# A change to a kernel

A Trainium2 kernel in Tile. Each change is traced through the code before it is run; then its result is given, and at the end why.

## The inputs

From the reference program:

~~~python
kernel_name = 'mk_gnn_resnorm_d1_gnn_r8_42d599'
_drawn_inputs = setup_inputs
def setup_inputs(seed: int=0):
    np.random.seed(seed)
    _w = jnp.asarray
    def _rec_inputs():
        import jax
        import jax.numpy as jnp
        _gk = jax.random.key(seed)
        x = -0.000202 + 1 * jax.random.normal(jax.random.fold_in(_gk, 1), (6250, 128), jnp.float32)
        src = jax.random.randint(jax.random.fold_in(_gk, 2), (100000,), 0, 6250, jnp.int32)
        dst = jnp.minimum((6250 * jax.random.uniform(jax.random.fold_in(_gk, 3), (100000,)) ** 2.0).astype(jnp.int32), 49999)
        _o = jnp.argsort(dst, stable=True)
        src = src[_o]
        dst = dst[_o]
        return (x, src, dst)
    x, src, dst = _rec_inputs()
    def _L0_gnn_setup():
        import jax, jax.numpy as jnp
        import numpy as np
        N_NODES = 6250
        N_EDGES = 100000
        NODE_DIM = 128
        HIDDEN = 256
        def _glorot(key, shape):
            fan_in, fan_out = (shape[0], shape[1])
            lim = np.sqrt(6.0 / (fan_in + fan_out)).astype(np.float32)
            return jax.random.uniform(key, shape, jnp.float32, -lim, lim)
        key = jax.random.key(seed)
        ks = jax.random.split(key, 12)
        node_features = jax.random.normal(ks[0], (N_NODES, NODE_DIM), jnp.float32)
        edge_index = jax.random.randint(ks[1], (2, N_EDGES), 0, N_NODES, jnp.int64)
        return {'node_features': node_features, 'edge_index': edge_index, 'Wm1': _glorot(ks[2], (2 * NODE_DIM, HIDDEN)), 'bm1': jnp.zeros((HIDDEN,), jnp.float32), 'Wm2': _glorot(ks[3], (HIDDEN, HIDDEN)), 'bm2': jnp.zeros((HIDDEN,), jnp.float32), 'Wm3': _glorot(ks[4], (HIDDEN, NODE_DIM)), 'bm3': jnp.zeros((NODE_DIM,), jnp.float32), 'Wn1': _glorot(ks[5], (2 * NODE_DIM, HIDDEN)), 'bn1': jnp.zeros((HIDDEN,), jnp.float32), 'Wn2': _glorot(ks[6], (HIDDEN, NODE_DIM)), 'bn2': jnp.zeros((NODE_DIM,), jnp.float32)}
    _L0_gnn_all = _L0_gnn_setup()
    _L0_gnn_in = {k: v for k, v in _L0_gnn_all.items() if k in ('Wm1', 'bm1', 'Wm2', 'bm2', 'Wm3', 'bm3', 'Wn1', 'bn1', 'Wn2', 'bn2')}
    del _L0_gnn_all
    return {'x': x, 'src': src, 'dst': dst, 'L0_gnn_Wm1': _L0_gnn_in['Wm1'], 'L0_gnn_bm1': _L0_gnn_in['bm1'], 'L0_gnn_Wm2': _L0_gnn_in['Wm2'], 'L0_gnn_bm2': _L0_gnn_in['bm2'], 'L0_gnn_Wm3': _L0_gnn_in['Wm3'], 'L0_gnn_bm3': _L0_gnn_in['bm3'], 'L0_gnn_Wn1': _L0_gnn_in['Wn1'], 'L0_gnn_bn1': _L0_gnn_in['bn1'], 'L0_gnn_Wn2': _L0_gnn_in['Wn2'], 'L0_gnn_bn2': _L0_gnn_in['bn2']}
def setup_inputs(seed=0):
    import zlib
    import numpy as np
    out = dict(_drawn_inputs(seed))
    spreads = {'L0_gnn_bm1': (0.0, 0.79),
     'L0_gnn_bm2': (0.0, 0.382),
     'L0_gnn_bm3': (0.0, 0.382),
     'L0_gnn_bn1': (0.0, 0.1),
     'L0_gnn_bn2': (0.0, 0.1)}
    factors = {}
    for name, (base, spread) in spreads.items():
        noise = np.random.default_rng([zlib.crc32(name.encode()), seed]).standard_normal(out[name].shape)
        drawn = base * np.exp(spread * noise) if base else spread * noise
        out[name] = jnp.asarray(drawn.astype(out[name].dtype))
    for name, factor in factors.items():
        out[name] = (out[name] * factor).astype(out[name].dtype)
    return out
~~~

## The kernel

This version passes the check below.

~~~python
from contextlib import ExitStack
import concourse.bass as bass
import concourse.tile as tile
from concourse import mybir
from concourse.bass import ds
from concourse.masks import make_identity
from concourse._compat import with_exitstack
F32 = mybir.dt.float32
F32R = mybir.dt.float32r
I32 = mybir.dt.int32
AF = mybir.ActivationFunctionType
ALU = mybir.AluOpType
AX = mybir.AxisListType
ENG = mybir.EngineType
PSUM = bass.MemoryType.PSUM
DRAM = bass.MemoryType.DRAM
P = 128
EPS = 1e-5
NONE = 16384
WN = 32
WB = 64
@with_exitstack
def kernel_body(
    ctx: ExitStack,
    tc: tile.TileContext,
    x: bass.AP,
    src: bass.AP,
    dst: bass.AP,
    wm1: bass.AP,
    bm1: bass.AP,
    wm2: bass.AP,
    bm2: bass.AP,
    wm3: bass.AP,
    bm3: bass.AP,
    wn1: bass.AP,
    bn1: bass.AP,
    wn2: bass.AP,
    bn2: bass.AP,
    out: bass.AP,
):
    nc = tc.nc
    N, D = x.shape
    E = src.shape[0]
    H = wm1.shape[1]
    HC = H // P
    GT = 4
    NW = 2
    WE = 2 * P
    GE = GT * P
    NG = -(-E // GE)
    NGF = E // GE
    LAST = E - NGF * GE
    LT = -(-LAST // P)
    NT = -(-N // P)
    NTF = N // P
    NPAD = -(-(N - 1 + WB) // 16) * 16
    R = NG // 2
    assert D == P and HC == 2 and NG == NGF + 1 and NG == 2 * R and R <= P
    assert LT == 2 and N < NONE and NT * P < NPAD and WB == 2 * WN
    const = ctx.enter_context(tc.tile_pool(name="const", bufs=1))
    dram = ctx.enter_context(tc.tile_pool(name="dram", bufs=1, space=DRAM))
    srcT = const.tile([P, NG, GT], I32, name="srcT")
    dloc = const.tile([P, NG, GT], F32, name="dloc")
    pbase = const.tile([P, NG, NW], F32, name="pbase")
    tilei = const.tile([1, NG * GT], I32, name="tilei")
    basei = const.tile([1, NG * NW], I32, name="basei")
    morei = const.tile([1, NG], I32, name="morei")
    groups_i = const.tile([1, 1], I32, name="groups_i")
    x_sb = const.tile([P, NT, D], F32, name="x_sb")
    xT = const.tile([P, NT * P], F32, name="xT")
    acc = const.tile([P, HC + 1, NPAD], F32, name="acc")
    atab = dram.tile([NT * P, H], F32, name="atab")
    btab = dram.tile([NPAD, H], F32, name="btab")
    rtab = dram.tile([NT * P], F32, name="rtab")
    ident = const.tile([P, P], F32, name="ident")
    make_identity(nc, ident)
    ones = const.tile([P, P], F32, name="ones")
    nc.vector.memset(ones, 1.0)
    iota_n = const.tile([P, 1, WN], F32, name="iota_n")
    nc.gpsimd.iota(iota_n, pattern=[[0, 1], [1, WN]], base=0, channel_multiplier=0,
                   allow_small_or_imprecise_dtypes=True)
    iota_p = const.tile([P, 1], F32, name="iota_p")
    for k in range(2):
        nc.gpsimd.iota(iota_p[k * WB:(k + 1) * WB, :], pattern=[[0, 1]], base=0,
                       channel_multiplier=1, allow_small_or_imprecise_dtypes=True)
    eps = const.tile([P, 1], F32, name="eps")
    nc.vector.memset(eps, EPS)
    def load_rows(eng, t, edges):
        row = 2 * GE
        full = E // row // 16 * 16
        eng.dma_start(t[:full, :], edges[: full * row].rearrange("(r e) -> r e", e=row))
        for r in range(full, R):
            n = min(row, E - r * row)
            eng.dma_start(t[r:r + 1, :n], edges[r * row:r * row + n].rearrange("(r e) -> r e", r=1))
    w1 = const.tile([P, 2, H], F32, name="w1")
    w2 = const.tile([P, HC, H], F32, name="w2")
    w3 = const.tile([P, HC, D], F32, name="w3")
    b1 = const.tile([P, HC], F32, name="b1")
    b2 = const.tile([P, HC], F32, name="b2")
    nb2 = const.tile([P, 1, H], F32, name="nb2")
    b3 = const.tile([P, 1], F32, name="b3")
    b23 = const.tile([P, 1], F32, name="b23")
    bu1 = const.tile([P, HC], F32, name="bu1")
    bu2 = const.tile([P, 1, D], F32, name="bu2")
    edge = ExitStack()
    ld = edge.enter_context(tc.tile_pool(name="ld", bufs=4, side="right"))
    with tc.tile_pool(name="prep", bufs=1) as prep, tc.tile_pool(
        name="brow", bufs=4
    ) as brow, tc.tile_pool(name="pp", bufs=4, space=PSUM) as pp, tc.tile_pool(
        name="pb", bufs=3, space=PSUM
    ) as pb:
        src_i = prep.tile([R, 2 * GE], I32, name="src_i")
        dst_i = prep.tile([R, 2 * GE], I32, name="dst_i", tag="dst_i")
        tail = E // (2 * GE) // 16 * 16
        nc.vector.memset(src_i[tail:, :], 0)
        nc.vector.memset(dst_i[tail:, :], NONE)
        with tc.high_priority():
            nc.scalar.dma_start(w1, wm1.rearrange("(k p) h -> p k h", p=P))
            load_rows(nc.scalar, dst_i, dst)
            load_rows(nc.gpsimd, src_i, src)
            with nc.allow_non_contiguous_dma(reason="a bias, one value a partition"):
                nc.gpsimd.dma_start(b1, bm1.rearrange("(c p) -> p c", p=P))
                nc.gpsimd.dma_start(b2, bm2.rearrange("(c p) -> p c", p=P))
                nc.gpsimd.dma_start(b3, bm3.rearrange("(c p) -> p c", p=P))
                nc.gpsimd.dma_start(bu1, bn1.rearrange("(c p) -> p c", p=P))
            nc.gpsimd.dma_start(nb2[:, 0, :], bm2.rearrange("(o h) -> o h", o=1).to_broadcast([P, H]))
            nc.gpsimd.dma_start(bu2[:, 0, :], bn2.rearrange("(o h) -> o h", o=1).to_broadcast([P, D]))
            t = 0
            for n in (2, 2, 4, 8, 8, 8, 8, 8):
                n = min(n, NTF - t)
                nc.sync.dma_start(
                    x_sb[:, t:t + n, :],
                    x[t * P:(t + n) * P, :].rearrange("(t p) d -> p t d", p=P),
                )
                t += n
            assert t == NTF
            nc.sync.dma_start(x_sb[:N - NTF * P, NTF, :], x[NTF * P:, :])
        nc.sync.dma_start(w2, wm2.rearrange("(k p) h -> p k h", p=P))
        nc.sync.dma_start(w3, wm3.rearrange("(k p) h -> p k h", p=P))
        nc.vector.memset(xT[:, N:], 0.0)
        PIECE = NPAD // 8
        for c in range(HC + 1):
            for k in range(8):
                nc.gpsimd.memset(acc[:, c, k * PIECE:(k + 1) * PIECE], 0.0)
        nc.sync.dma_start(btab[NT * P:, :], acc[:NPAD - NT * P, 0, :H])
        src_f = src_i.bitcast(F32).rearrange("r (s e) -> r s e", s=2)
        dst_f = prep.tile([R, 2, GE], F32, name="dst_f")
        nc.vector.tensor_copy(dst_f.rearrange("r s e -> r (s e)"), dst_i)
        nc.vector.tensor_copy(src_f.rearrange("r s e -> r (s e)"), src_i)
        RT, RP = 2 * GT, 2 * NW
        RW = RT + RP + 2
        lm = prep.tile([R, RW, 1], F32, name="lm")
        least = lm[:, :RT, 0]
        pairs = lm[:, RT:RT + RP, 0]
        most = prep.tile([R, RT], F32, name="most")
        real = prep.tile([R, 2, GE], F32, name="real", tag="dst_i")
        nc.vector.tensor_reduce(least, dst_f.rearrange("r s (j e) -> r (s j) e", j=GT), AX.X, ALU.min)
        nc.vector.tensor_scalar_min(least, least, float(N - 1))
        halves = [lm[:, k:RT:2, 0] for k in range(2)]
        nc.vector.tensor_tensor(pairs, halves[0], halves[1], op=ALU.min)
        for half in halves:
            nc.vector.scalar_tensor_tensor(half, pairs, float(WB - WN), half, op0=ALU.add, op1=ALU.min)
        nc.vector.scalar_tensor_tensor(real, dst_f, float(N), dst_f, op0=ALU.is_lt, op1=ALU.mult)
        nc.vector.tensor_reduce(most, real.rearrange("r s (j e) -> r (s j) e", j=GT), AX.X, ALU.max)
        span_i = prep.tile([R, RT], I32, name="span_i")
        nc.vector.tensor_tensor(most, most, least, op=ALU.max)
        nc.vector.tensor_sub(span_i, most, least)
        nc.vector.tensor_scalar(span_i, span_i, 5, None, op0=ALU.logical_shift_right)
        more = prep.tile([R, RT], F32, name="more")
        nc.vector.tensor_copy(more, span_i)
        nc.vector.tensor_reduce(lm[:, RT + RP:, 0], more.rearrange("r (s j) -> r s j", s=2), AX.X, ALU.max)
        order = ExitStack()
        order.enter_context(tc.manual_schedule(engines={ENG.PE}))
        FIRST = 12
        def table(t0, m, k, tab, eng):
            bt = brow.tile([P, 4, H], F32, name="bt")
            for i in range(0, m, 2):
                n = min(2, m - i)
                pbt = pb.tile([P, 2, H], F32, name="pbt")
                for a in range(n):
                    nc.tensor.matmul(pbt[:, a, :], xT[:, (t0 + i + a) * P:(t0 + i + a + 1) * P], w1[:, k, :],
                                     start=True, stop=True)
                if (t0 >= FIRST or k == 1) and (t0 + i) // 2 % 3:
                    nc.vector.tensor_copy(bt[:, i:i + n], pbt[:, :n])
                else:
                    nc.scalar.copy(bt[:, i:i + n], pbt[:, :n])
            eng.dma_start(tab[t0 * P:(t0 + m) * P, :].rearrange("(t p) h -> p t h", p=P), bt[:, :m, :])
        def turn(t0):
            m = min(4, NT - t0)
            pt = pp.tile([P, 4, P], F32, name="pt", tag="pp")
            for i in range(m):
                n = min(P, N - (t0 + i) * P)
                nc.tensor.transpose(pt[:, i, :n], x_sb[:n, t0 + i, :], ident[:n, :n])
            w = min(m * P, N - t0 * P)
            nc.scalar.copy(xT[:, t0 * P:t0 * P + w], pt.rearrange("p i n -> p (i n)")[:, :w])
        def a_rows(t0):
            if t0 + 4 < NT:
                turn(t0 + 4)
            table(t0, min(4, NT - t0), 0, atab, nc.sync)
        turn(0)
        for t0 in range(0, FIRST, 4):
            a_rows(t0)
        def spread_out(k, n):
            diag = prep.tile([R, GT, R], F32, name="diag", bufs=2)
            nc.vector.tensor_tensor(diag[:, :n], ident[:R, :R].rearrange("p (o r) -> p o r", o=1).to_broadcast([R, n, R]),
                                    lm[:, k:k + n].to_broadcast([R, n, R]), op=ALU.mult)
            spread = pp.tile([P, GT, R], F32, name="spread", tag="pp")
            nc.tensor.matmul(spread[:, :n], ones[:R, :], diag[:, :n], start=True, stop=True)
            return spread[:, :n]
        base = prep.tile([P, R, RT], F32, name="base")
        for k in range(2):
            spread = spread_out(k * GT, GT)
            nc.vector.tensor_copy(base[:, :, k * GT:(k + 1) * GT], spread.rearrange("p w r -> p r w"))
        nc.vector.tensor_copy(tilei, base[0:1].rearrange("p r w -> p (r w)"))
        spread = spread_out(RT, RP)
        nc.vector.tensor_copy(basei.rearrange("p (r w) -> p r w", w=RP), spread[0:1].rearrange("p w r -> p r w"))
        nc.vector.tensor_scalar(pbase.rearrange("p (r s) w -> p r (s w)", s=2), spread.rearrange("p w r -> p r w"),
                                iota_p, None, op0=ALU.add)
        spread = spread_out(RT + RP, 2)
        more_w = prep.tile([1, NG], F32, name="more_w")
        nc.vector.tensor_copy(more_w.rearrange("p (r w) -> p r w", w=2), spread[0:1].rearrange("p w r -> p r w"))
        nc.vector.tensor_copy(morei, more_w)
        most_more = prep.tile([1, 1], F32, name="most_more")
        nc.vector.tensor_reduce(most_more, more_w[:, :NGF], AX.X, ALU.max)
        nc.vector.tensor_scalar(groups_i, most_more, 1.0, float(NGF), op0=ALU.min, op1=ALU.mult)
        for s in range(2):
            ps = pp.tile([P, GT, R], F32, name="ps", tag="pp")
            pd = pp.tile([P, GT, R], F32, name="pd", tag="pp")
            for j in range(GT):
                nc.tensor.transpose(pd[:, j, :], dst_f[:, s, j * P:(j + 1) * P], ident[:R, :R])
                nc.tensor.transpose(ps[:, j, :], src_f[:, s, j * P:(j + 1) * P], ident[:R, :R])
            nc.vector.tensor_copy(
                srcT.rearrange("p (r s) j -> p s j r", s=2)[:, s], ps)
            nc.vector.tensor_sub(
                dloc.rearrange("p (r s) j -> p s j r", s=2)[:, s], pd,
                base[:, :, s * GT:(s + 1) * GT].rearrange("p r j -> p j r"))
        for t0 in range(FIRST, NT, 4):
            a_rows(t0)
        pb3 = pp.tile([P, 1], F32, name="pb3", tag="pp")
        for c in range(HC):
            nc.tensor.matmul(pb3, w3[:, c, :], b2[:, c:c + 1], start=(c == 0), stop=(c == HC - 1))
        nc.vector.tensor_add(b23, b3, pb3)
        nc.vector.tensor_scalar(nb2, nb2, -1.0, None, op0=ALU.mult)
        for t0 in range(0, NT, 4):
            table(t0, min(4, NT - t0), 1, btab, nc.scalar)
    dst_row = dst.rearrange("(o e) -> o e", o=1)
    late = ctx.enter_context(tc.tile_pool(name="late", bufs=1))
    wu1 = late.tile([P, 2, H], F32, name="wu1")
    wu2 = late.tile([P, HC, D], F32, name="wu2")
    nc.sync.dma_start(wu1, wn1.rearrange("(k p) h -> p k h", p=P))
    nc.sync.dma_start(wu2, wn2.rearrange("(k p) h -> p k h", p=P))
    with edge, tc.tile_pool(name="wk", bufs=2) as wk, tc.tile_pool(
        name="p1", bufs=4, space=PSUM
    ) as p1, tc.tile_pool(name="p2", bufs=2, space=PSUM) as p2, tc.tile_pool(
        name="pa", bufs=1, space=PSUM
    ) as pa, tc.tile_pool(name="pt", bufs=1, space=PSUM) as ptp:
        NH2 = 3
        h2s = [wk.tile([P, GT, H + 1], F32, name=f"h2_{i}", bufs=1) for i in range(NH2)]
        for t in h2s:
            nc.vector.memset(t[:, :, H:], 1.0)
        def fetch(g, idx, nt, firsts):
            ag = ld.tile([P, GT, H], F32, name="ag")
            for j in range(nt):
                nc.gpsimd.indirect_dma_start(
                    out=ag[:, j, :], out_offset=None, in_=atab[:, :],
                    in_offset=bass.IndirectOffsetOnAxis(ap=idx[:, j:j + 1], axis=0))
            db = ld.tile([P, GE], I32, name="db", bufs=3)
            if nt < GT:
                nc.vector.memset(db, NONE)
                nc.sync.dma_start(db[:, :LAST], dst_row[:, ds(g * GE, LAST)].to_broadcast([P, LAST]))
            else:
                nc.sync.dma_start(db, dst_row[:, ds(g * GE, GE)].to_broadcast([P, GE]))
            bw = ld.tile([P, NW, H], F32, name="bw", bufs=3)
            for w, first in enumerate(firsts):
                for k in range(2):
                    nc.sync.dma_start(bw[k * WB:(k + 1) * WB, w, :], btab[ds(first, WB), :])
            return ag, db, bw
        def hot(got, pb_cols, dl, nt):
            ag, db, bw = got
            nw = nt // 2
            bs = wk.tile([P, NW, H], F32R, name="bs")
            nc.scalar.copy(bs[:, :nw], bw[:, :nw])
            nc.vector.tensor_sub(bs[WB:, :nw], bw[WB:, :nw], bs[WB:, :nw].bitcast(F32))
            oht = wk.tile([P, GE], F32R, name="oht")
            for w in range(nw):
                edges = slice(w * WE, (w + 1) * WE)
                nc.vector.tensor_scalar(oht[:, edges], db[:, edges], pb_cols[:, w:w + 1], None, op0=ALU.is_equal)
            oh = wk.tile([P, GT, WN], F32, name="oh", bufs=3)
            nc.vector.tensor_tensor(oh[:, :nt, :], iota_n.to_broadcast([P, nt, WN]),
                                    dl.rearrange("p (j o) -> p j o", o=1).to_broadcast([P, nt, WN]),
                                    op=ALU.is_equal)
            return bs, oht, oh
        def first_layer(ag, bs, oht, nt):
            ne = nt * P
            phs = [p1.tile([P, GE], F32, name="ph") for _ in range(HC)]
            for c in range(HC):
                for j in range(nt):
                    nc.tensor.matmul(phs[c][:, j * P:(j + 1) * P], ag[:, j, c * P:(c + 1) * P], ident,
                                     is_transpose=True, start=(j == 0), stop=False,
                                     skip_group_check=True)
            for w in range(nt // 2):
                edges = slice(w * WE, (w + 1) * WE)
                for c in range(HC):
                    nc.tensor.matmul(phs[c][:, edges], bs[:, w, c * P:(c + 1) * P], oht[:, edges],
                                     start=False, stop=True, skip_group_check=True)
            h1 = wk.tile([P, HC, GE], F32, name="h1")
            for c in range(HC):
                nc.scalar.activation(h1[:, c, :ne], phs[c][:, :ne], AF.Relu, bias=b1[:, c:c + 1])
            return h1
        def second_layer(h1, h2, nt):
            for j0 in range(0, nt, 2):
                ph2 = p2.tile([P, 2, H], F32, name="ph2")
                for a in range(2):
                    for c in range(HC):
                        nc.tensor.matmul(ph2[:, a, :], h1[:, c, (j0 + a) * P:(j0 + a + 1) * P],
                                         w2[:, c, :], start=(c == 0), stop=(c == HC - 1))
                nc.vector.tensor_tensor(h2[:, j0:j0 + 2, :H], ph2, nb2.to_broadcast([P, 2, H]), op=ALU.max)
        def sums(oh, h2, nt):
            n = nt * WN
            pg = pa.tile([P, H + 1], F32, name="pg")
            for j in range(nt):
                nc.tensor.matmul(pg[j * WN:(j + 1) * WN, :], oh[:, j, :], h2[:, j, :],
                                 start=True, stop=True, skip_group_check=True)
            part = wk.tile([P, H + 1], F32, name="part")
            nc.scalar.copy(part[:n, :], pg[:n, :])
            return part
        def add_up(part, firsts, nt):
            n = nt * WN
            pt = ptp.tile([P, HC + 1, P], F32, name="pt")
            for c in range(HC + 1):
                rows = part[:n, c * P:(c + 1) * P] if c < HC else part[:n, H:].to_broadcast([n, P])
                nc.tensor.matmul(pt[:, c, :n], rows, ident[:n, :n], is_transpose=True,
                                 start=True, stop=True, skip_group_check=True)
            for j, first in enumerate(firsts):
                window = acc[:, :, ds(first, WN)]
                nc.vector.tensor_add(window, window, pt[:, :, j * WN:(j + 1) * WN])
        def load_bases(ap, n, engine):
            return [nc.values_load(
                ap[:, k:k + 1], engines=(engine,), min_val=0, max_val=N - 1,
                skip_runtime_bounds_check_because="the least of a window's destinations, or that "
                "and further windows, held to the nodes") for k in range(n)]
        x2 = x_sb
        def double(t):
            n = min(P, N - t * P)
            nc.vector.scalar_tensor_tensor(x2[:n, t, :], x_sb[:n, t, :], 2.0, bu2[:n, 0, :],
                                           op0=ALU.mult, op1=ALU.add)
        ahead = 2
        st = {}
        for i in range(NG + ahead + 2):
            if 4 <= i < 4 + NT:
                double(i - 4)
            if i < NG:
                nt = GT if i < NGF else LT
                firsts = load_bases(basei[0:1, i * NW:(i + 1) * NW], nt // 2, ENG.SP)
                st[i] = dict(nt=nt, got=fetch(i, srcT[:, i, :], nt, firsts))
            if True:
                g = i - ahead
                if 0 <= g < NG:
                    s = st[g]
                    bs, oht, s["oh"] = hot(s["got"], pbase[:, g, :], dloc[:, g, :s["nt"]], s["nt"])
                    s["firsts"] = load_bases(tilei[0:1, g * GT:(g + 1) * GT], s["nt"], ENG.DVE)
                    s["h1"] = first_layer(s["got"][0], bs, oht, s["nt"])
                k = g - 2
                if 0 <= k < NG:
                    s = st[k]
                    s["part"] = sums(s["oh"], s["h2"], s["nt"])
                m = g - 1
                if 0 <= m < NG:
                    s = st[m]
                    s["h2"] = h2s[m % NH2]
                    second_layer(s["h1"], s["h2"], s["nt"])
                if 0 <= k < NG:
                    s = st.pop(k)
                    add_up(s["part"], s["firsts"], s["nt"])
        order.close()
        def further(g, nt):
            more = nc.values_load(
                morei[0:1, ds(g, 1)], min_val=0, max_val=(N - 1) // WN,
                skip_runtime_bounds_check_because="the difference of two nodes over 32")
            with tc.For_i(0, more, 1):
                for t, by in ((basei[0:1, ds(g * NW, NW)], float(WN)), (tilei[0:1, ds(g * GT, GT)], float(WN)),
                              (pbase[:, ds(g, 1), :], float(WN)), (dloc[:, ds(g, 1), :], -float(WN))):
                    nc.vector.tensor_scalar(t, t, by, None, op0=ALU.add)
                idx = wk.tile([P, GT], I32, name="idx")
                nc.vector.tensor_copy(idx, srcT[:, ds(g, 1), :].rearrange("p o j -> p (o j)"))
                pbc = wk.tile([P, NW], F32, name="pbc")
                nc.vector.tensor_copy(pbc, pbase[:, ds(g, 1), :].rearrange("p o w -> p (o w)"))
                dl = wk.tile([P, GT], F32, name="dl")
                nc.vector.tensor_copy(dl, dloc[:, ds(g, 1), :].rearrange("p o j -> p (o j)"))
                bi = wk.tile([1, NW], I32, name="bi")
                nc.vector.tensor_scalar_min(bi, basei[0:1, ds(g * NW, NW)], float(N - 1))
                ti = wk.tile([1, GT], I32, name="ti")
                nc.vector.tensor_scalar_min(ti, tilei[0:1, ds(g * GT, GT)], float(N - 1))
                got = fetch(g, idx, nt, load_bases(bi, nt // 2, ENG.SP))
                bs, oht, oh = hot(got, pbc, dl[:, :nt], nt)
                h1 = first_layer(got[0], bs, oht, nt)
                second_layer(h1, h2s[0], nt)
                add_up(sums(oh, h2s[0], nt), load_bases(ti, nt, ENG.DVE), nt)
        groups = nc.values_load(
            groups_i[0:1, 0:1], min_val=0, max_val=NGF,
            skip_runtime_bounds_check_because="0 or the number of groups, by its computation")
        with tc.For_i(0, groups, 1) as g:
            further(g, GT)
        further(NGF, LT)
    NB = 4 * P
    with tc.tile_pool(name="nd", bufs=2) as nd, tc.tile_pool(name="nr", bufs=1) as nr, tc.tile_pool(
        name="pm", bufs=2, space=PSUM
    ) as pm, tc.tile_pool(name="pu", bufs=4, space=PSUM) as pu, tc.tile_pool(
        name="po", bufs=2, space=PSUM
    ) as po:
        NC = NT * P // P
        rcol = nr.tile([P, NC], F32, name="rcol")
        nc.sync.dma_start(rcol, acc[0:1, HC, :NT * P].rearrange("o (p n) -> o p n", n=NC))
        nc.vector.tensor_scalar_max(rcol, rcol, 1.0)
        nc.vector.reciprocal(rcol, rcol)
        nc.sync.dma_start(rtab.rearrange("(p n) -> p n", n=NC), rcol)
        rrow = rtab.rearrange("(o n) -> o n", o=1)
        for n0 in range(0, N, NB):
            w = min(NB, N - n0)
            nodes = slice(n0, n0 + w)
            rc = nd.tile([P, NB], F32, name="rc", bufs=4)
            nc.sync.dma_start(rc[:, :w], rrow[:, nodes].to_broadcast([P, w]))
            some = nd.tile([P, NB], F32, name="some")
            nc.vector.tensor_scalar_min(some[:, :w], acc[:, HC, nodes], 1.0)
            mean = nd.tile([P, HC, NB], F32, name="mean")
            for c in range(HC):
                nc.vector.tensor_mul(mean[:, c, :w], acc[:, c, nodes], rc[:, :w])
            puts = []
            for c in range(HC):
                put = pu.tile([P, NB], F32, name="put")
                nc.tensor.matmul(put[:, :w], wu1[:, 0, c * P:(c + 1) * P], xT[:, nodes], start=True, stop=False)
                puts.append(put)
            pmt = pm.tile([P, NB], F32, name="pmt")
            for c in range(HC):
                nc.tensor.matmul(pmt[:, :w], w3[:, c, :], mean[:, c, :w], start=(c == 0), stop=(c == HC - 1))
            agg = some
            nc.vector.scalar_tensor_tensor(agg[:, :w], some[:, :w], b23, pmt[:, :w],
                                           op0=ALU.mult, op1=ALU.add)
            u = nd.tile([P, HC, NB], F32, name="u")
            for c in range(HC):
                nc.tensor.matmul(puts[c][:, :w], wu1[:, 1, c * P:(c + 1) * P], agg[:, :w], start=False, stop=True)
                nc.scalar.activation(u[:, c, :w], puts[c][:, :w], AF.Relu, bias=bu1[:, c:c + 1])
            k = -(-w // P)
            r = min(P, w)
            t0 = n0 // P
            pot = po.tile([P, 4, D], F32, name="pot")
            for i in range(k):
                for c in range(HC):
                    nc.tensor.matmul(pot[:r, i, :], u[:, c, i * P:i * P + r], wu2[:, c, :],
                                     start=(c == 0), stop=(c == HC - 1))
            y = nd.tile([P, 4, D], F32, name="y")
            nc.vector.tensor_add(y[:r, :k, :], x2[:r, t0:t0 + k, :], pot[:r, :k, :])
            st = nd.tile([P, 4, 6], F32, name="st")
            mv = nd.tile([P, 4, 2], F32, name="mv")
            for i in range(k):
                nc.vector.bn_stats(st[:r, i, :], y[:r, i, :])
                nc.vector.bn_aggr(mv[:r, i, :], st[:r, i, :])
            sd = nd.tile([P, 4], F32, name="sd")
            nc.scalar.activation(sd[:r, :k], mv[:r, :k, 1], AF.Sqrt, bias=eps[:r])
            rs = nd.tile([P, 4], F32, name="rs")
            nc.vector.reciprocal(rs[:r, :k], sd[:r, :k])
            sh = nd.tile([P, 4], F32, name="sh")
            nc.vector.scalar_tensor_tensor(sh[:r, :k], mv[:r, :k, 0], -1.0, rs[:r, :k],
                                           op0=ALU.mult, op1=ALU.mult)
            o = nd.tile([P, 4, D], F32, name="o")
            for i in range(k):
                nc.scalar.activation(o[:r, i, :], y[:r, i, :], AF.Identity, bias=sh[:r, i:i + 1],
                                     scale=rs[:r, i:i + 1])
            if r == P:
                nc.sync.dma_start(out[nodes, :].rearrange("(t p) d -> p t d", p=P), o[:, :k, :])
            else:
                nc.sync.dma_start(out[nodes, :], o[:r, 0, :])
_INS = ['x', 'src', 'dst', 'L0_gnn_Wm1', 'L0_gnn_bm1', 'L0_gnn_Wm2', 'L0_gnn_bm2', 'L0_gnn_Wm3',
        'L0_gnn_bm3', 'L0_gnn_Wn1', 'L0_gnn_bn1', 'L0_gnn_Wn2', 'L0_gnn_bn2']
_OUTS = [((6250, 128), 'float32')]
def kernel(**inputs):
    import numpy as _np
    import concourse.bacc as _bacc
    import concourse.tile as _tile
    from concourse import mybir as _mybir
    from concourse.bass_utils import run_bass_kernel_spmd as _run
    nc = _bacc.Bacc("TRN2", target_bir_lowering=False, num_devices=1)
    arrays, args = {}, []
    for name in _INS:
        a = _np.ascontiguousarray(inputs[name])
        arrays[f"in_{name}_dram"] = a
        args.append(nc.dram_tensor(f"in_{name}_dram", a.shape, _mybir.dt.from_np(a.dtype), kind="ExternalInput").ap())
    for i, (shape, dtype) in enumerate(_OUTS):
        dt = _mybir.dt.from_np(_np.dtype(dtype))
        args.append(nc.dram_tensor(f"out_{i}_dram", shape, dt, kind="ExternalOutput").ap())
    with _tile.TileContext(nc) as tc:
        kernel_body(tc, *args)
    r = _run(nc, [arrays], core_ids=[0])
    got = tuple(r.results[0][f"out_{i}_dram"] for i in range(len(_OUTS)))
    return got[0]
~~~

## The check

Each version is built for the chip and then run in the instruction-level simulator with its race detector on. The run must end, and the outputs must be finite and agree with the reference within bounds. A version can fail by a data race, a semaphore race, a deadlock, NaN or inf, wrong values, a read of memory that it has not written, or a refusal by the build. The simulator fills memory that was never written with NaN and refuses most reads of bytes that still belong to an earlier tile. Tile gives a tile its slot at its first write; tiles of one tag take their slots in the order in which the code first writes them, while other ready work may be reordered; a deadlock over slots is found when the kernel is built.

## Change 1, to the kernel above

~~~diff
--- before.py
+++ after.py
@@ -6,7 +6,6 @@
 from concourse.masks import make_identity
 from concourse._compat import with_exitstack
 F32 = mybir.dt.float32
-F32R = mybir.dt.float32r
 I32 = mybir.dt.int32
 AF = mybir.ActivationFunctionType
 ALU = mybir.AluOpType
@@ -18,7 +17,6 @@
 EPS = 1e-5
 NONE = 16384
 WN = 32
-WB = 64
 @with_exitstack
 def kernel_body(
     ctx: ExitStack,
@@ -44,8 +42,6 @@
     H = wm1.shape[1]
     HC = H // P
     GT = 4
-    NW = 2
-    WE = 2 * P
     GE = GT * P
     NG = -(-E // GE)
     NGF = E // GE
@@ -53,17 +49,16 @@
     LT = -(-LAST // P)
     NT = -(-N // P)
     NTF = N // P
-    NPAD = -(-(N - 1 + WB) // 16) * 16
+    NPAD = -(-(N - 1 + WN) // 16) * 16
     R = NG // 2
     assert D == P and HC == 2 and NG == NGF + 1 and NG == 2 * R and R <= P
-    assert LT == 2 and N < NONE and NT * P < NPAD and WB == 2 * WN
+    assert LT == 2 and N < NONE and NT * P < NPAD and GT * WN == P
     const = ctx.enter_context(tc.tile_pool(name="const", bufs=1))
     dram = ctx.enter_context(tc.tile_pool(name="dram", bufs=1, space=DRAM))
     srcT = const.tile([P, NG, GT], I32, name="srcT")
     dloc = const.tile([P, NG, GT], F32, name="dloc")
-    pbase = const.tile([P, NG, NW], F32, name="pbase")
+    pbase = const.tile([P, NG], F32, name="pbase")
     tilei = const.tile([1, NG * GT], I32, name="tilei")
-    basei = const.tile([1, NG * NW], I32, name="basei")
     morei = const.tile([1, NG], I32, name="morei")
     groups_i = const.tile([1, 1], I32, name="groups_i")
     x_sb = const.tile([P, NT, D], F32, name="x_sb")
@@ -80,8 +75,8 @@
     nc.gpsimd.iota(iota_n, pattern=[[0, 1], [1, WN]], base=0, channel_multiplier=0,
                    allow_small_or_imprecise_dtypes=True)
     iota_p = const.tile([P, 1], F32, name="iota_p")
-    for k in range(2):
-        nc.gpsimd.iota(iota_p[k * WB:(k + 1) * WB, :], pattern=[[0, 1]], base=0,
+    for k in range(GT):
+        nc.gpsimd.iota(iota_p[k * WN:(k + 1) * WN, :], pattern=[[0, 1]], base=0,
                        channel_multiplier=1, allow_small_or_imprecise_dtypes=True)
     eps = const.tile([P, 1], F32, name="eps")
     nc.vector.memset(eps, EPS)
@@ -147,19 +142,14 @@
         dst_f = prep.tile([R, 2, GE], F32, name="dst_f")
         nc.vector.tensor_copy(dst_f.rearrange("r s e -> r (s e)"), dst_i)
         nc.vector.tensor_copy(src_f.rearrange("r s e -> r (s e)"), src_i)
-        RT, RP = 2 * GT, 2 * NW
-        RW = RT + RP + 2
+        RT = 2 * GT
+        RW = RT + 2
         lm = prep.tile([R, RW, 1], F32, name="lm")
         least = lm[:, :RT, 0]
-        pairs = lm[:, RT:RT + RP, 0]
         most = prep.tile([R, RT], F32, name="most")
         real = prep.tile([R, 2, GE], F32, name="real", tag="dst_i")
         nc.vector.tensor_reduce(least, dst_f.rearrange("r s (j e) -> r (s j) e", j=GT), AX.X, ALU.min)
         nc.vector.tensor_scalar_min(least, least, float(N - 1))
-        halves = [lm[:, k:RT:2, 0] for k in range(2)]
-        nc.vector.tensor_tensor(pairs, halves[0], halves[1], op=ALU.min)
-        for half in halves:
-            nc.vector.scalar_tensor_tensor(half, pairs, float(WB - WN), half, op0=ALU.add, op1=ALU.min)
         nc.vector.scalar_tensor_tensor(real, dst_f, float(N), dst_f, op0=ALU.is_lt, op1=ALU.mult)
         nc.vector.tensor_reduce(most, real.rearrange("r s (j e) -> r (s j) e", j=GT), AX.X, ALU.max)
         span_i = prep.tile([R, RT], I32, name="span_i")
@@ -168,7 +158,7 @@
         nc.vector.tensor_scalar(span_i, span_i, 5, None, op0=ALU.logical_shift_right)
         more = prep.tile([R, RT], F32, name="more")
         nc.vector.tensor_copy(more, span_i)
-        nc.vector.tensor_reduce(lm[:, RT + RP:, 0], more.rearrange("r (s j) -> r s j", s=2), AX.X, ALU.max)
+        nc.vector.tensor_reduce(lm[:, RT:, 0], more.rearrange("r (s j) -> r s j", s=2), AX.X, ALU.max)
         order = ExitStack()
         order.enter_context(tc.manual_schedule(engines={ENG.PE}))
         FIRST = 12
@@ -212,11 +202,11 @@
             spread = spread_out(k * GT, GT)
             nc.vector.tensor_copy(base[:, :, k * GT:(k + 1) * GT], spread.rearrange("p w r -> p r w"))
         nc.vector.tensor_copy(tilei, base[0:1].rearrange("p r w -> p (r w)"))
-        spread = spread_out(RT, RP)
-        nc.vector.tensor_copy(basei.rearrange("p (r w) -> p r w", w=RP), spread[0:1].rearrange("p w r -> p r w"))
-        nc.vector.tensor_scalar(pbase.rearrange("p (r s) w -> p r (s w)", s=2), spread.rearrange("p w r -> p r w"),
-                                iota_p, None, op0=ALU.add)
-        spread = spread_out(RT + RP, 2)
+        for j in range(GT):
+            quarter = slice(j * WN, (j + 1) * WN)
+            nc.vector.tensor_scalar(pbase[quarter].rearrange("p (r s) -> p r s", s=2), base[quarter, :, j::GT],
+                                    iota_p[quarter], None, op0=ALU.add)
+        spread = spread_out(RT, 2)
         more_w = prep.tile([1, NG], F32, name="more_w")
         nc.vector.tensor_copy(more_w.rearrange("p (r w) -> p r w", w=2), spread[0:1].rearrange("p w r -> p r w"))
         nc.vector.tensor_copy(morei, more_w)
@@ -250,7 +240,7 @@
     nc.sync.dma_start(wu1, wn1.rearrange("(k p) h -> p k h", p=P))
     nc.sync.dma_start(wu2, wn2.rearrange("(k p) h -> p k h", p=P))
     with edge, tc.tile_pool(name="wk", bufs=2) as wk, tc.tile_pool(
-        name="p1", bufs=4, space=PSUM
+        name="p1", bufs=1, space=PSUM
     ) as p1, tc.tile_pool(name="p2", bufs=2, space=PSUM) as p2, tc.tile_pool(
         name="pa", bufs=1, space=PSUM
     ) as pa, tc.tile_pool(name="pt", bufs=1, space=PSUM) as ptp:
@@ -259,54 +249,53 @@
         for t in h2s:
             nc.vector.memset(t[:, :, H:], 1.0)
         def fetch(g, idx, nt, firsts):
-            ag = ld.tile([P, GT, H], F32, name="ag")
+            ag = ld.tile([P, GT, H], F32, name="ag", bufs=5)
             for j in range(nt):
                 nc.gpsimd.indirect_dma_start(
                     out=ag[:, j, :], out_offset=None, in_=atab[:, :],
                     in_offset=bass.IndirectOffsetOnAxis(ap=idx[:, j:j + 1], axis=0))
-            db = ld.tile([P, GE], I32, name="db", bufs=3)
+            db = ld.tile([P, P], I32, name="db")
             if nt < GT:
                 nc.vector.memset(db, NONE)
-                nc.sync.dma_start(db[:, :LAST], dst_row[:, ds(g * GE, LAST)].to_broadcast([P, LAST]))
+                for j in range(nt):
+                    n = min(P, LAST - j * P)
+                    nc.sync.dma_start(db[j * WN:(j + 1) * WN, :n],
+                                      dst_row[:, ds(g * GE + j * P, n)].to_broadcast([WN, n]))
             else:
-                nc.sync.dma_start(db, dst_row[:, ds(g * GE, GE)].to_broadcast([P, GE]))
-            bw = ld.tile([P, NW, H], F32, name="bw", bufs=3)
-            for w, first in enumerate(firsts):
-                for k in range(2):
-                    nc.sync.dma_start(bw[k * WB:(k + 1) * WB, w, :], btab[ds(first, WB), :])
+                edges = dst_row[:, ds(g * GE, GE)].rearrange("o (j e) -> j o e", e=P)
+                nc.sync.dma_start(db, edges.to_broadcast([GT, WN, P]))
+            bw = ld.tile([P, H], F32, name="bw")
+            for j, first in enumerate(firsts):
+                nc.sync.dma_start(bw[j * WN:(j + 1) * WN, :], btab[ds(first, WN), :])
             return ag, db, bw
-        def hot(got, pb_cols, dl, nt):
-            ag, db, bw = got
-            nw = nt // 2
-            bs = wk.tile([P, NW, H], F32R, name="bs")
-            nc.scalar.copy(bs[:, :nw], bw[:, :nw])
-            nc.vector.tensor_sub(bs[WB:, :nw], bw[WB:, :nw], bs[WB:, :nw].bitcast(F32))
-            oht = wk.tile([P, GE], F32R, name="oht")
-            for w in range(nw):
-                edges = slice(w * WE, (w + 1) * WE)
-                nc.vector.tensor_scalar(oht[:, edges], db[:, edges], pb_cols[:, w:w + 1], None, op0=ALU.is_equal)
-            oh = wk.tile([P, GT, WN], F32, name="oh", bufs=3)
+        def hot(db, pb_col, dl, nt):
+            oht = wk.tile([P, P], F32, name="oht", bufs=4)
+            nc.vector.tensor_scalar(oht, db, pb_col, None, op0=ALU.is_equal)
+            oh = wk.tile([P, GT, WN], F32, name="oh", bufs=6)
             nc.vector.tensor_tensor(oh[:, :nt, :], iota_n.to_broadcast([P, nt, WN]),
                                     dl.rearrange("p (j o) -> p j o", o=1).to_broadcast([P, nt, WN]),
                                     op=ALU.is_equal)
-            return bs, oht, oh
-        def first_layer(ag, bs, oht, nt):
-            ne = nt * P
-            phs = [p1.tile([P, GE], F32, name="ph") for _ in range(HC)]
-            for c in range(HC):
-                for j in range(nt):
-                    nc.tensor.matmul(phs[c][:, j * P:(j + 1) * P], ag[:, j, c * P:(c + 1) * P], ident,
-                                     is_transpose=True, start=(j == 0), stop=False,
-                                     skip_group_check=True)
-            for w in range(nt // 2):
-                edges = slice(w * WE, (w + 1) * WE)
+            return oht, oh
+        def first_layers(groups):
+            ph = p1.tile([P, GT, 2 * HC, P], F32, name="ph")
+            for s, (ag, bw, oht, nt, h1) in enumerate(groups):
                 for c in range(HC):
-                    nc.tensor.matmul(phs[c][:, edges], bs[:, w, c * P:(c + 1) * P], oht[:, edges],
-                                     start=False, stop=True, skip_group_check=True)
-            h1 = wk.tile([P, HC, GE], F32, name="h1")
-            for c in range(HC):
-                nc.scalar.activation(h1[:, c, :ne], phs[c][:, :ne], AF.Relu, bias=b1[:, c:c + 1])
-            return h1
+                    for j in range(nt):
+                        nc.tensor.matmul(ph[:, j, s * HC + c, :], ag[:, j, c * P:(c + 1) * P], ident,
+                                         is_transpose=True, start=(s == 0 and c == 0), stop=False,
+                                         skip_group_check=True)
+            for s, (ag, bw, oht, nt, h1) in enumerate(groups):
+                for c in range(HC):
+                    for j in range(nt):
+                        rows = slice(j * WN, (j + 1) * WN)
+                        nc.tensor.matmul(ph[:, j, s * HC + c, :], bw[rows, c * P:(c + 1) * P], oht[rows, :],
+                                         start=False, stop=True, skip_group_check=True)
+            for s, (ag, bw, oht, nt, h1) in enumerate(groups):
+                for c in range(HC):
+                    nc.scalar.activation(h1[:, c, :nt * P].rearrange("p (j e) -> p j e", e=P),
+                                         ph[:, :nt, s * HC + c, :], AF.Relu, bias=b1[:, c:c + 1])
+        def new_h1():
+            return wk.tile([P, HC, GE], F32, name="h1", bufs=4)
         def second_layer(h1, h2, nt):
             for j0 in range(0, nt, 2):
                 ph2 = p2.tile([P, 2, H], F32, name="ph2")
@@ -344,56 +333,67 @@
             n = min(P, N - t * P)
             nc.vector.scalar_tensor_tensor(x2[:n, t, :], x_sb[:n, t, :], 2.0, bu2[:n, 0, :],
                                            op0=ALU.mult, op1=ALU.add)
-        ahead = 2
         st = {}
-        for i in range(NG + ahead + 2):
-            if 4 <= i < 4 + NT:
-                double(i - 4)
-            if i < NG:
-                nt = GT if i < NGF else LT
-                firsts = load_bases(basei[0:1, i * NW:(i + 1) * NW], nt // 2, ENG.SP)
-                st[i] = dict(nt=nt, got=fetch(i, srcT[:, i, :], nt, firsts))
-            if True:
-                g = i - ahead
+        for i in range(R + 3):
+            if 2 <= i < 2 + NT:
+                double(i - 2)
+            if i < R:
+                for g in (2 * i, 2 * i + 1):
+                    nt = GT if g < NGF else LT
+                    firsts = load_bases(tilei[0:1, g * GT:(g + 1) * GT], nt, ENG.SP)
+                    st[g] = dict(nt=nt, got=fetch(g, srcT[:, g, :], nt, firsts))
+            g0 = 2 * (i - 1)
+            if 0 <= g0 < NG:
+                parts = []
+                for g in (g0, g0 + 1):
+                    s = st[g]
+                    ag, db, bw = s.pop("got")
+                    oht, s["oh"] = hot(db, pbase[:, g:g + 1], dloc[:, g, :s["nt"]], s["nt"])
+                    s["firsts"] = load_bases(tilei[0:1, g * GT:(g + 1) * GT], s["nt"], ENG.DVE)
+                    s["h1"] = new_h1()
+                    parts.append((ag, bw, oht, s["nt"], s["h1"]))
+                first_layers(parts)
+            def second(g):
                 if 0 <= g < NG:
                     s = st[g]
-                    bs, oht, s["oh"] = hot(s["got"], pbase[:, g, :], dloc[:, g, :s["nt"]], s["nt"])
-                    s["firsts"] = load_bases(tilei[0:1, g * GT:(g + 1) * GT], s["nt"], ENG.DVE)
-                    s["h1"] = first_layer(s["got"][0], bs, oht, s["nt"])
-                k = g - 2
-                if 0 <= k < NG:
-                    s = st[k]
+                    s["h2"] = h2s[g % NH2]
+                    second_layer(s["h1"], s["h2"], s["nt"])
+            def sum_up(g):
+                if 0 <= g < NG:
+                    s = st[g]
                     s["part"] = sums(s["oh"], s["h2"], s["nt"])
-                m = g - 1
-                if 0 <= m < NG:
-                    s = st[m]
-                    s["h2"] = h2s[m % NH2]
-                    second_layer(s["h1"], s["h2"], s["nt"])
-                if 0 <= k < NG:
-                    s = st.pop(k)
+            def add(g):
+                if 0 <= g < NG:
+                    s = st.pop(g)
                     add_up(s["part"], s["firsts"], s["nt"])
+            add(g0 - 4)
+            sum_up(g0 - 3)
+            second(g0 - 2)
+            add(g0 - 3)
+            second(g0 - 1)
+            sum_up(g0 - 2)
+        assert not st
         order.close()
         def further(g, nt):
             more = nc.values_load(
                 morei[0:1, ds(g, 1)], min_val=0, max_val=(N - 1) // WN,
                 skip_runtime_bounds_check_because="the difference of two nodes over 32")
             with tc.For_i(0, more, 1):
-                for t, by in ((basei[0:1, ds(g * NW, NW)], float(WN)), (tilei[0:1, ds(g * GT, GT)], float(WN)),
-                              (pbase[:, ds(g, 1), :], float(WN)), (dloc[:, ds(g, 1), :], -float(WN))):
+                for t, by in ((tilei[0:1, ds(g * GT, GT)], float(WN)), (pbase[:, ds(g, 1)], float(WN)),
+                              (dloc[:, ds(g, 1), :], -float(WN))):
                     nc.vector.tensor_scalar(t, t, by, None, op0=ALU.add)
                 idx = wk.tile([P, GT], I32, name="idx")
                 nc.vector.tensor_copy(idx, srcT[:, ds(g, 1), :].rearrange("p o j -> p (o j)"))
-                pbc = wk.tile([P, NW], F32, name="pbc")
-                nc.vector.tensor_copy(pbc, pbase[:, ds(g, 1), :].rearrange("p o w -> p (o w)"))
+                pbc = wk.tile([P, 1], F32, name="pbc")
+                nc.vector.tensor_copy(pbc, pbase[:, ds(g, 1)])
                 dl = wk.tile([P, GT], F32, name="dl")
                 nc.vector.tensor_copy(dl, dloc[:, ds(g, 1), :].rearrange("p o j -> p (o j)"))
-                bi = wk.tile([1, NW], I32, name="bi")
-                nc.vector.tensor_scalar_min(bi, basei[0:1, ds(g * NW, NW)], float(N - 1))
                 ti = wk.tile([1, GT], I32, name="ti")
                 nc.vector.tensor_scalar_min(ti, tilei[0:1, ds(g * GT, GT)], float(N - 1))
-                got = fetch(g, idx, nt, load_bases(bi, nt // 2, ENG.SP))
-                bs, oht, oh = hot(got, pbc, dl[:, :nt], nt)
-                h1 = first_layer(got[0], bs, oht, nt)
+                ag, db, bw = fetch(g, idx, nt, load_bases(ti, nt, ENG.SP))
+                oht, oh = hot(db, pbc, dl[:, :nt], nt)
+                h1 = new_h1()
+                first_layers([(ag, bw, oht, nt, h1)])
                 second_layer(h1, h2s[0], nt)
                 add_up(sums(oh, h2s[0], nt), load_bases(ti, nt, ENG.DVE), nt)
         groups = nc.values_load(
~~~

### Trace

1. The hunks, in order.
- `F32R`, `WB`, `NW`, `WE` removed; `NPAD` now uses `WN`.
- `pbase` becomes [128, NG]; `basei` removed; `iota_p` written in four quarters.
- `lm` loses `pairs`; `RW = RT + 2`; `pbase` built from `base` per quarter.
- PSUM pool `p1` goes to `bufs=1`.
- `fetch`: `ag` 5 slots, `db` [128,128], `bw` [128,256], one 32-row window per tile.
- `hot` returns `oht` [128,128] (4 slots) and `oh` (6 slots).
- `first_layers`: one PSUM tile `ph` [128,4,4,128] for two groups; K=32 matmuls; `h1` 4 slots.
- Main loop runs in pairs, `R + 3` trips, new stage order.
- `further` adapted.

2. Constants. N=6250, E=100000, GE=512, NG=196, NGF=195, LAST=160, LT=2, NT=49, R=98. NPAD = ceil(6281/16)*16 = 393*16 = 6288. `NT * P` = 6272 < 6288, so the assertion holds. PIECE = 786 and 8*786 = 6288, so the memsets cover `acc`. `btab[6272:]` has 16 rows, filled from `acc[:16, 0, :H]`. The largest window starts at 6249 and ends at row 6280, inside both `btab` and `acc`.

3. `lm` and `pbase`. `lm` columns 0..7 hold `least`, 8..9 the `more` maxima; `spread_out(RT, 2)` reads columns 8..9. `base[p, r, s*4+j]` is the least destination of tile j of group 2r+s. `base[quarter, :, j::GT]` picks columns j and j+4, shape [32,98,2], matching `pbase[quarter]` as (r s). So `pbase[32j+q, g] = least(g,j) + q`. Input, pointer scalar and output all start at partition 32j. All four quarters are written in prep, before the first `hot`.

4. `db` and `oht`. For a full group, the source is [4,32,128] with a zero step in the middle, giving partition 32j+q the destinations of tile j's 128 edges. The elements number 16384 on both sides, and the skill's DMA rules allow a repeated source. `oht[32j+q, e]` = 1 where dst = least_j + q. For group 195: memset to NONE, then j=0 with n=128 and j=1 with n=32, ending at edge 99840+160 = 100000. `bw` partitions 64..127 stay unwritten there, but `rows` only reaches j<2, partitions 0..63. `oht` reads all of `db`, which the memset wrote.

5. Does dropping `pairs` change the windows? Each tile's `bw` window, `oht` and `dloc` now share the same base `least`, width 32. An edge outside its window has a zero `oh` row and contributes nothing; `further` shifts `tilei`, `pbase` and `dloc` by 32 and picks it up. `more` is the span shifted right by 5, which fits that width.

6. PSUM space. `ph` is 4*4*128*4 = 8192 bytes, four banks. With `p2` 2, `pa` 1 (1028 bytes), `pt` 1 (1536 bytes) the total is 8 banks. `ph[:, j]` is 4*128*4 = 2048 bytes, so tile j owns bank j.

7. Row tiles and banks. The K=32 matmul for j reads `bw[rows]` and `oht[rows]` from partition 32j, so it uses row tile j. The Trainium skill, "PSUM — Partial Sum Buffer", says two TensorE writes from different row tiles into one bank at once collide. Consecutive instructions step j, and each j writes bank j only, so no bank sees two 32-row tiles. A full-row transpose also writes bank j earlier. In a full pair the last transpose (s=1, c=1, j=3) is in bank 3 and the next matmul is in bank 0. The Trainium skill, "TensorE: Matmul & The Clock Gate", states that matmuls start and end in program order, and it allows a tile position of 96. The remaining doubt: the four row tiles live in one Tile tile rather than four. Their byte ranges and banks are disjoint, so no ordering is needed between them.

8. Written-bits. `start=(s == 0 and c == 0)` fires once per bank j, clearing the bank's bits over all 128 partitions. The other three transposes into that bank find clear bits and overwrite. By the PSUM page, an fp32 transpose sets its bits, so each `start=False` matmul adds onto it. No later `start=True` touches the bank before the adds. Last pair: group 194 (s=0, nt=4) clears banks 0..3, group 195 uses banks 0..1, and its activation reads `ph[:, :2, 2+c, :]`, which are written. In `further`, s=0 clears banks j<nt. Every read slice has a writer.

9. Stage order. Trip i, g0 = 2(i-1). Trip 1: first layers of 0,1. Trip 2 (g0=2): second(0), second(1), sum_up(0). Trip 3 (g0=4): add(0), sum_up(1), second(2), add(1), second(3), sum_up(2). Last trips: g0=196 gives add(192), sum_up(193), second(194), add(193), second(195), sum_up(194); g0=198 (i=100=R+2) gives add(194), sum_up(195), add(195). `st` ends empty. `double` runs for i=2..50, t=0..48.

10. Does `h2s[g % 3]` get overwritten early? second(g0-2) shares a buffer with g0-5, summed in the previous trip as its sum_up(g0'-3). second(g0-1) shares with g0-4, summed at the end of the previous trip. Example: second(3) overwrites h2s[0] in trip 3; sum_up(0) ran in trip 2.

11. Slots, with TensorE in program order.
- `oh`: at trip i's `hot`, groups g0-3..g0-1 are unsummed, plus two new: 5 of 6.
- `h1`: g0-2, g0-1 await `second`, plus two new: 4 of 4. The new ones take the slots of g0-4, g0-3, released in the previous trip.
- `part` (2 slots): part(g0-4) is read by add before sum_up(g0-3); part(g0-3) is read before sum_up(g0-2). At most two are live.
- `db`, `bw` get `ld`'s 4; `ag` has 5. Fetched groups 2i, 2i+1 plus unconsumed 2i-2, 2i-1 make 4. The fetch needs slots of 2i-4, 2i-3, consumed a trip earlier.
- `ph` (1 slot): waits on the previous trip's activations, which need only earlier matmuls and an `h1` slot freed earlier.
No wait points forward in program order.

12. SBUF per partition. `ld` before: 4*4096 + 3*2048 + 3*2048 = 28672; now 5*4096 + 4*512 + 4*1024 = 26624. `wk` main changed tags before: `bs` 4096, `oht` 4096, `oh` 1536, `h1` 8192 = 17920; now 2048 + 3072 + 16384 = 21504. `const` loses 784 (`pbase`), `basei`, and 384 from `acc`. Net edge-phase growth is 3584 - 2048 - 1168 = 368 bytes at most; the prep phase shrinks.

13. Registers. Vector-side `firsts` are loaded at `hot` and used two trips later: before a trip's adds, groups g0-4..g0+1 are live, 24 values against 12 earlier. The SP side loads 8 per trip. The Trainium skill does not say how many registers an engine offers, so this stays an open risk rather than a finding.

14. Weighing. No step shows a fault certain on the printed lines. The open risks, in the order met: a build refusal over register count or the three-dimensional `db` broadcast; then a bank-conflict report on `ph`. The riskiest new access is the K=32 matmul into `ph[:, j, s * HC + c, :]`, closed by the shape `[P, GT, 2 * HC, P]`, which gives each row tile its own bank, and by the single `start` per bank. The forecast is a pass.

Verdict before the run: it passes the check (chance of passing: 66 in 100).

### Result

The version passed the check. It also gave the right result on a Trainium2 chip.

## Why change 1 passed

A near version failed with a data race:

~~~text
PsumBankConflict: PSUM bank conflict (core 0): PE WRITE(ph_760) and the earlier PE WRITE(ph_760) both use PSUM bank 0, partitions 0-31, and nothing orders them: the earlier instruction is PE instruction #185 and engine PE is only synchronized with PE instructions through #168. PSUM collision: two Tensor Engine matmuls from different row tiles (stationary operands at SBUF partitions 0 and 32, tiling mode 32x128) write the same PSUM bank quadrant (partitions 0-127 and 0-127) without ordering. The PE array runs different row tiles of one tiling mode concurrently; on trn2 this is NRT error 1004 (PSUM_COLLISION) at 4 or more fp32 columns per matmul and silently wrong sums at 1-2 columns.
[cut]
~~~

From that version to this one (the hunks that bear on the fault; 2 others are left out):

~~~diff
--- before.py
+++ after.py
@@ -241,5 +241,5 @@
     nc.sync.dma_start(wu2, wn2.rearrange("(k p) h -> p k h", p=P))
     with edge, tc.tile_pool(name="wk", bufs=2) as wk, tc.tile_pool(
-        name="p1", bufs=4, space=PSUM
+        name="p1", bufs=1, space=PSUM
     ) as p1, tc.tile_pool(name="p2", bufs=2, space=PSUM) as p2, tc.tile_pool(
         name="pa", bufs=1, space=PSUM
@@ -277,26 +277,22 @@
                                     op=ALU.is_equal)
             return oht, oh
-        def first_layers(parts):
-            banks = []
-            for ag, bw, oht, js, h1 in parts:
+        def first_layers(groups):
+            ph = p1.tile([P, GT, 2 * HC, P], F32, name="ph")
+            for s, (ag, bw, oht, nt, h1) in enumerate(groups):
                 for c in range(HC):
-                    ph = p1.tile([P, GE], F32, name="ph")
-                    banks.append((ph, c, ag, bw, oht, js))
-                    for k, j in enumerate(js):
-                        nc.tensor.matmul(ph[:, k * P:(k + 1) * P], ag[:, j, c * P:(c + 1) * P], ident,
-                                         is_transpose=True, start=(k == 0), stop=False,
+                    for j in range(nt):
+                        nc.tensor.matmul(ph[:, j, s * HC + c, :], ag[:, j, c * P:(c + 1) * P], ident,
+                                         is_transpose=True, start=(s == 0 and c == 0), stop=False,
                                          skip_group_check=True)
-            for r in range(GT):
-                for b, (ph, c, ag, bw, oht, js) in enumerate(banks):
-                    j = (r + b) % GT
-                    if j in js:
-                        k = js.index(j)
+            for s, (ag, bw, oht, nt, h1) in enumerate(groups):
+                for c in range(HC):
+                    for j in range(nt):
                         rows = slice(j * WN, (j + 1) * WN)
-                        nc.tensor.matmul(ph[:, k * P:(k + 1) * P], bw[rows, c * P:(c + 1) * P], oht[rows, :],
+                        nc.tensor.matmul(ph[:, j, s * HC + c, :], bw[rows, c * P:(c + 1) * P], oht[rows, :],
                                          start=False, stop=True, skip_group_check=True)
-            for k, (ag, bw, oht, js, h1) in enumerate(parts):
+            for s, (ag, bw, oht, nt, h1) in enumerate(groups):
                 for c in range(HC):
-                    nc.scalar.activation(h1[:, c, js[0] * P:(js[-1] + 1) * P], banks[k * HC + c][0][:, :len(js) * P],
-                                         AF.Relu, bias=b1[:, c:c + 1])
+                    nc.scalar.activation(h1[:, c, :nt * P].rearrange("p (j e) -> p j e", e=P),
+                                         ph[:, :nt, s * HC + c, :], AF.Relu, bias=b1[:, c:c + 1])
         def new_h1():
             return wk.tile([P, HC, GE], F32, name="h1", bufs=4)
~~~

The risk was the new 32-row matmul, whose operands `bw[rows, ...]` and `oht[rows, :]` start at partition 32j, in row tile j. The rule comes from the Trainium skill, "PSUM — Partial Sum Buffer", and the near version's message agrees: matmuls from different row tiles of one tiling mode must not write one bank quadrant unordered.

`ph = p1.tile([P, GT, 2 * HC, P], F32, name="ph")` keeps that rule. `ph[:, j]` is 4*128*4 = 2048 bytes, one bank, and `ph[:, j, s * HC + c, :]` sends row tile j to bank j alone. The tile takes four banks, so `bufs=1` holds the total at 8.

In the near version `p1.tile([P, GE], F32, name="ph")` was one bank, and `ph[:, k * P:(k + 1) * P]` put up to four row tiles into it. The rotation `j = (r + b) % GT` only spaced them in program order and added no wait. The message names stationary operands at partitions 0 and 32 in bank 0: likely r=0 and r=1 with b=0. That version on a chip: not run.

The kernel before the change also had a `[P, GE]` tile, but `bs[:, w, ...]` spanned all 128 partitions, so no two row tiles met. The changed version was right on a chip.

The trace in hindsight. Steps 6 and 7 decided it: `ph[:, j]` is 2048 bytes, so each row tile writes its own bank. Step 8 closed the written-bits with one `start` per bank.

The result settles the open doubts. Four row tiles in one Tile tile raised no bank conflict (steps 7 and 14). The 24 live Vector-side `firsts` values (step 13) and the three-dimensional `db` broadcast both built, and the chip's result was right. No step rested on left-out lines; step 13 left the register count open instead of guessing.

To carry over. When a change cuts a matmul's contraction to 32-partition slices at different start partitions, work out in bytes which PSUM bank each row tile writes, and check that no two share a bank quadrant without a wait. Spacing them apart in program order does not order them.
